# Tighter schedule for the x transposes, copies, down projections and x loads in the second half of the hyper-adapter kernel

A Trainium2 kernel in raw Bass, reviewed for correctness before it was run.

## The reference

~~~python
import numpy as np
import jax
import jax.numpy as jnp
def _softmax(x, axis=-1):
    return jax.nn.softmax(x, axis=axis)
def _gelu(x):
    return jax.nn.gelu(x, approximate=True)
def _silu(x):
    return jax.nn.silu(x)
def _sigmoid(x):
    return jax.nn.sigmoid(x)
def _layernorm(x, axis=-1, eps=1e-05):
    m = jnp.mean(x, axis=axis, keepdims=True)
    v = jnp.var(x, axis=axis, keepdims=True)
    return (x - m) / jnp.sqrt(v + eps)
def _scatter_add(tgt, idx, src, axis=0):
    return tgt.at[idx].add(src)
def _segment_sum(src, seg, n):
    return jax.ops.segment_sum(src, seg, n)
kernel_name = 'mk_cond_seq_d1_seqx_r2_d9a2a7'
def setup_inputs(seed: int=0):
    np.random.seed(seed)
    _w = jnp.asarray
    def _rec_inputs():
        import jax
        import jax.numpy as jnp
        _rk = jax.random.key(seed)
        x = -0.000125 + 0.9999 * jax.random.normal(jax.random.fold_in(_rk, 1), (4, 1024, 512), jnp.float32)
        _lenS = 1024 - jax.random.randint(jax.random.fold_in(_rk, 7), (4,), 0, max(1, 1024 // 4) + 1, jnp.int32)
        _lenS2 = 1024 - jax.random.randint(jax.random.fold_in(_rk, 8), (4,), 0, max(1, 1024 // 4) + 1, jnp.int32)
        cond_256 = 0.0061147 + 1.02565 * jax.random.normal(jax.random.fold_in(_rk, 11), (4, 128), jnp.float32)
        return (x, cond_256)
    x, cond_256 = _rec_inputs()
    def _L0_cond_setup():
        import jax, jax.numpy as jnp
        import numpy as np
        DIM = 512
        BN = 128
        H = 128
        DELTA_SCALE = 0.1
        key = jax.random.key(seed)
        ks = jax.random.split(key, 10)
        B, L = (16, 1024)
        def init(k, shape, fan_in):
            bound = 1.0 / np.sqrt(fan_in)
            return jax.random.uniform(k, shape, jnp.float32, -bound, bound)
        return {'x': jax.random.normal(ks[0], (B, L, DIM), jnp.float32), 'h_lang': jax.random.normal(ks[1], (B, H), jnp.float32), 'Wd': init(ks[2], (BN, DIM), DIM), 'bd': init(ks[3], (BN,), DIM), 'Wu': init(ks[4], (DIM, BN), BN), 'bu': init(ks[5], (DIM,), BN), 'Wdd': init(ks[6], (BN * DIM, H), H), 'bdd': init(ks[7], (BN * DIM,), H), 'Wdu': init(ks[8], (DIM * BN, H), H), 'bdu': init(ks[9], (DIM * BN,), H)}
    _L0_cond_all = _L0_cond_setup()
    _L0_cond_in = {k: v for k, v in _L0_cond_all.items() if k in ('Wd', 'bd', 'Wu', 'bu', 'Wdd', 'bdd', 'Wdu', 'bdu')}
    del _L0_cond_all
    return {'x': x, 'cond_256': cond_256, 'L0_cond_Wd': _L0_cond_in['Wd'], 'L0_cond_bd': _L0_cond_in['bd'], 'L0_cond_Wu': _L0_cond_in['Wu'], 'L0_cond_bu': _L0_cond_in['bu'], 'L0_cond_Wdd': _L0_cond_in['Wdd'], 'L0_cond_bdd': _L0_cond_in['bdd'], 'L0_cond_Wdu': _L0_cond_in['Wdu'], 'L0_cond_bdu': _L0_cond_in['bdu']}
def reference(x, cond_256, L0_cond_Wd, L0_cond_bd, L0_cond_Wu, L0_cond_bu, L0_cond_Wdd, L0_cond_bdd, L0_cond_Wdu, L0_cond_bdu):
    import jax
    import jax.numpy as jnp
    def _L0_cond_ref(x, h_lang, Wd, bd, Wu, bu, Wdd, bdd, Wdu, bdu):
        import jax, jax.numpy as jnp
        import numpy as np
        DIM = 512
        BN = 128
        H = 128
        DELTA_SCALE = 0.1
        B, L, D = x.shape
        dWd = ((h_lang @ Wdd.T + bdd) * DELTA_SCALE).reshape(B, BN, D)
        dWu = ((h_lang @ Wdu.T + bdu) * DELTA_SCALE).reshape(B, D, BN)
        Wd_b = Wd + dWd
        Wu_b = Wu + dWu
        down = jax.nn.relu(jnp.einsum('bld,bnd->bln', x, Wd_b) + bd)
        up = jnp.einsum('bln,bdn->bld', down, Wu_b) + bu
        return x + up
    x = _L0_cond_ref(x, cond_256, L0_cond_Wd, L0_cond_bd, L0_cond_Wu, L0_cond_bu, L0_cond_Wdd, L0_cond_bdd, L0_cond_Wdu, L0_cond_bdu)
    return x
_drawn_inputs = setup_inputs
def setup_inputs(seed=0):
    import zlib
    import numpy as np
    out = dict(_drawn_inputs(seed))
    spreads = {}
    factors = {'L0_cond_bd': 4.991}
    for name, (base, spread) in spreads.items():
        noise = np.random.default_rng([zlib.crc32(name.encode()), seed]).standard_normal(out[name].shape)
        drawn = base * np.exp(spread * noise) if base else spread * noise
        out[name] = jnp.asarray(drawn.astype(out[name].dtype))
    for name, factor in factors.items():
        out[name] = (out[name] * factor).astype(out[name].dtype)
    return out
~~~

## The kernel before

This version passed the check below.

~~~python
from contextlib import ExitStack
import concourse.bass as bass
from concourse import mybir
P = 128
QUAD = 32
B, L, D, N, H = 4, 1024, 512, 128, 128
DELTA_SCALE = 0.1
K = 16
CHUNK_ROWS = P * K
R = H // QUAD
Q = P // QUAD
COLS = K * QUAD
SLOTS = 4
CHUNKS = D * N // CHUNK_ROWS
GROUPS = CHUNKS // SLOTS
GROUP_CHUNKS_LOOPED = 2 * SLOTS
TURNS = CHUNKS // GROUP_CHUNKS_LOOPED
SQ = SLOTS * Q
PART = SQ * B
FILL = SLOTS * P + SQ * B
FILL_STEP = P + Q * B
W_RING = 4
C = D // P
I = L // P
UNIT_I = 2
DOWN_UNITS = B * I // UNIT_I
BATCH_UNITS = I // UNIT_I
BANK_C = 2
BANK_RING = 4
X_BANKS = DOWN_UNITS * C // BANK_C
HALF = D // 2
UP_I = 2
UP_UNITS = B * I // UP_I
X_TURN_AT = [t for t in range(DOWN_UNITS)]
X_COPY_AT = [t + 2 for t in X_TURN_AT]
DOWN_AT = [t + 3 for t in X_TURN_AT]
XT_RING = 3
UP_START = 19
UP_AT_A = {}
UP_AT_B = {}
_v = 0
for _t in range(UP_START, CHUNKS):
    if _t % 4 == 2 and _v < UP_UNITS:
        UP_AT_A[_t] = _v
        _v += 1
    if _v < UP_UNITS:
        UP_AT_B[_t] = _v
        _v += 1
assert _v == UP_UNITS
UP_LAG = 2
BU_AT = {v + 3: v for v in range(UP_UNITS)}
BU_DVE_UNITS = UP_UNITS // 2
BU_DVE_AT = CHUNKS - BU_DVE_UNITS // 2
X_PIECES = 2 * B
X_LOAD_AT = {0: 0, **{2 * h + 1: h for h in range(1, X_PIECES)}}
BOTH_FROM = 2
ONE_FROM = 22
def later(count, back):
    return not isinstance(count, int) or count >= back
def hyper_adapter(nc, x, cond, Wd, bd, Wu, bu, Wdd, bdd, Wdu, bdu, out):
    fp32, fp32r = mybir.dt.float32, mybir.dt.float32r
    ALU = mybir.AluOpType
    ACT = mybir.ActivationFunctionType
    wdd_chunks = Wdd.rearrange("(c p k) h -> c p (k h)", p=P, k=K)
    wdu_chunks = Wdu.rearrange("(c p k) h -> c p (k h)", p=P, k=K)
    x_rows = x.rearrange("b (p i) d -> b p i d", p=P)
    out_rows = out.rearrange("b (p i) d -> b p i d", p=P)
    ctx = ExitStack()
    with ctx:
        def sb(name, shape, dt=fp32):
            return ctx.enter_context(nc.sbuf_tensor(name, shape, dt))
        def pb(name, shape, dt=fp32):
            return ctx.enter_context(nc.psum_tensor(name, shape, dt))
        def sem(name):
            return ctx.enter_context(nc.semaphore(name))
        xs = sb("xs", [P, B, I, D])
        w = sb("w", [P, W_RING, K * H])
        tA = sb("tA", [P, 2, 2, COLS])
        tB = sb("tB", [P, 2, 2, COLS])
        hiA = sb("hiA", [P, 2, 2, COLS], fp32r)
        loA = sb("loA", [P, 2, 2, COLS], fp32r)
        hiB = sb("hiB", [P, 2, 2, COLS], fp32r)
        loB = sb("loB", [P, 2, 2, COLS], fp32r)
        g_rows = sb("g_rows", [P, 2, COLS])
        wd_b = sb("wd_b", [P, C, B, N])
        wu_b = sb("wu_b", [P, B, D])
        down = sb("down", [P, B, I, P])
        xt = sb("xt", [P, XT_RING, C, UNIT_I * P])
        base_u = sb("base_u", [P, D])
        st_split = sb("st_split", [P, R, FILL], fp32r)
        ident = sb("ident", [P, P])
        bu_all = sb("bu_all", [P, D])
        bd_col = sb("bd_col", [P, 1])
        h32 = sb("h32", [P, R, B])
        h_hi = sb("h_hi", [P, R, B], fp32r)
        h_lo = sb("h_lo", [P, R, B], fp32r)
        cond_rows = xt[0:B, 0, 0, 0:H].rearrange("b (r i) -> b r i", i=QUAD)
        cond_rep = xt[0:B, 0, 1:3, :].rearrange("b c (r q i) -> b (c r) q i", q=Q, i=QUAD)
        st_full = xs[:, B - 1, I - 3:I, :].rearrange("p i d -> p (i d)")[:, 0:2 * FILL].rearrange(
            "p (r z) -> p r z", z=FILL)
        base_d = xs[:, B - 1, I - 4, :].rearrange("p (c n) -> p c n", c=C)
        st_full2 = wd_b[:].rearrange("p c b n -> p (c b n)")[:, 0:FILL].rearrange(
            "p (r z) -> p r z", z=FILL)
        nat = [down[:, b, 0:C, :] for b in range(B)]
        wd_nat, bdd_nat, wu_nat, bdu_nat = nat
        acc = [pb(f"acc{n}", [P, COLS]) for n in range(2)]
        gt = pb("gt", [P, C, P])
        dn = pb("dn", [P, UNIT_I * P])
        bank = [pb(f"bank{n}", [P, UP_I * HALF]) for n in range(BANK_RING)]
        cond_loaded = sem("cond_loaded")
        base_d_loaded = sem("base_d_loaded")
        base_u_loaded = sem("base_u_loaded")
        w_loaded = [sem(f"w_loaded{n}") for n in range(W_RING)]
        x_loaded = [sem(f"x_loaded{h}") for h in range(X_PIECES)]
        ident_zeroed = sem("ident_zeroed")
        ident_ready = sem("ident_ready")
        stationaries_zeroed = sem("stationaries_zeroed")
        cond_spread = sem("cond_spread")
        cond_turned = sem("cond_turned")
        h_copied = sem("h_copied")
        full_ready = sem("full_ready")
        split_ready = sem("split_ready")
        base_summed = sem("base_summed")
        base_turned = sem("base_turned")
        base_ready = sem("base_ready")
        tA_ready = sem("tA_ready")
        tB_ready = sem("tB_ready")
        hiA_ready = sem("hiA_ready")
        hiB_ready = sem("hiB_ready")
        loA_ready = sem("loA_ready")
        loB_ready = sem("loB_ready")
        sumA_done = sem("sumA_done")
        sumB_done = sem("sumB_done")
        g_ready = sem("g_ready")
        g_turned = sem("g_turned")
        part1_added = sem("part1_added")
        group_added = sem("group_added")
        x_turned = sem("x_turned")
        x_copied = sem("x_copied")
        down_summed = sem("down_summed")
        down_ready = sem("down_ready")
        bu_added = sem("bu_added")
        bu_added_late = sem("bu_added_late")
        up_summed = sem("up_summed")
        unit_final = sem("unit_final")
        out_stored = sem("out_stored")
        block = ctx.enter_context(nc.Block())
        def place(st, part, q):
            v = st[QUAD * q:QUAD * (q + 1)].rearrange("p r (s z) -> p r s z", z=FILL_STEP)
            return v[:, :, :, part * PART + q * B:part * PART + (q + 1) * B]
        def unit_x(v):
            half, b, i0 = v // UP_UNITS, v % UP_UNITS // (I // UP_I), v % (I // UP_I) * UP_I
            return xs[:, b, i0:i0 + UP_I, half * HALF:(half + 1) * HALF]
        def unit_bu(v):
            half = v // UP_UNITS
            bu_half = bu_all[:, half * HALF:(half + 1) * HALF]
            return bu_half.unsqueeze(1).to_broadcast([P, UP_I, HALF])
        def spread(h, q, quarters):
            rows = h[QUAD * q:QUAD * (q + 1), 0:quarters]
            return rows.unsqueeze(2).to_broadcast([QUAD, quarters, SLOTS, B])
        @block.sync
        def _(sp):
            def load_chunk(c, chunk, slot):
                if later(c, W_RING):
                    sp.wait_ge(tA_ready, c - W_RING + 1)
                sp.dma_start(w[:, slot, :], chunk).then_inc(w_loaded[slot], 16)
            def load_x(h):
                i = slice(h % 2 * I // 2, (h % 2 + 1) * I // 2)
                sp.dma_start(xs[:, h // 2, i], x_rows[h // 2, :, i]).then_inc(x_loaded[h], 16)
            def turn(it):
                for u in range(GROUP_CHUNKS_LOOPED):
                    c = GROUP_CHUNKS_LOOPED * it + u
                    load_chunk(c, wdd_chunks[c], u % W_RING)
                    if u == 1 and isinstance(it, int):
                        load_base_d()
            def load_base_d():
                sp.dma_start(wd_nat, Wd.rearrange("n (c d) -> n c d", c=C)).then_inc(base_d_loaded, 16)
                sp.dma_start(bdd_nat, bdd.rearrange("(n c d) -> n c d", c=C, d=P)).then_inc(base_d_loaded, 16)
            def load_base_u():
                sp.dma_start(wu_nat, Wu.rearrange("(c d) n -> d c n", c=C)).then_inc(base_u_loaded, 16)
                sp.dma_start(bdu_nat, bdu.rearrange("(c d n) -> d c n", c=C, n=N)).then_inc(base_u_loaded, 16)
                sp.dma_start(bu_all[:], bu.rearrange("(o d) -> o d", o=1).to_broadcast([P, D])
                             ).then_inc(base_u_loaded, 16)
                sp.dma_start(bd_col[:], bd.rearrange("(p o) -> p o", o=1)).then_inc(base_u_loaded, 16)
            sp.dma_start(cond_rows, cond.rearrange("b (r i) -> b r i", i=QUAD)).then_inc(cond_loaded, 16)
            turn(0)
            with sp.Fori(1, TURNS) as it:
                turn(it)
            def store(v, units):
                half, b, i0 = v // UP_UNITS, v % UP_UNITS // (I // UP_I), v % (I // UP_I) * UP_I
                i0 -= (units - 1) * UP_I
                sp.wait_ge(unit_final, v + 1)
                sp.dma_start(out_rows[b, :, i0:i0 + units * UP_I, half * HALF:(half + 1) * HALF],
                             xs[:, b, i0:i0 + units * UP_I, half * HALF:(half + 1) * HALF]
                             ).then_inc(out_stored, 16)
            stores = 0
            at = {t: v for d in (UP_AT_A, UP_AT_B) for t, v in d.items() if v % 4 == 3}
            for t in range(CHUNKS):
                if t in X_LOAD_AT:
                    load_x(X_LOAD_AT[t])
                if t == 1:
                    load_base_u()
                load_chunk(CHUNKS + t, wdu_chunks[t], t % W_RING)
                if t - UP_LAG - W_RING - 1 in at:
                    store(at.pop(t - UP_LAG - W_RING - 1), 4)
                    stores += 1
            for t in sorted(at):
                store(at[t], 4)
                stores += 1
            for v in range(UP_UNITS + 1, 2 * UP_UNITS, 2):
                store(v, 2)
                stores += 1
            sp.wait_ge(out_stored, 16 * stores)
        @block.vector
        def _(dve):
            dve.wait_ge(cond_loaded, 16)
            nc.vector.tensor_copy(cond_rep, cond_rows.unsqueeze(2).to_broadcast([B, R, Q, QUAD])
                                  ).then_inc(cond_spread, 1)
            dve.wait_ge(cond_turned, 1)
            nc.vector.tensor_copy(h32[:], gt[:, 0, 0:R * B].rearrange("p (r b) -> p r b", b=B)
                                  ).then_inc(h_copied, 1)
            dve.wait_ge(h_copied, 1)
            nc.vector.tensor_copy(h_hi[:], h32[:]).then_inc(h_copied, 1)
            dve.wait_ge(h_copied, 2)
            nc.vector.tensor_tensor(h_lo[:], h32[:], h_hi[:].bitcast(fp32), ALU.subtract
                                    ).then_inc(h_copied, 1)
            dve.wait_ge(h_copied, 3)
            dve.wait_ge(stationaries_zeroed, 1)
            for q in range(Q):
                nc.vector.tensor_copy(place(st_full, 0, q), spread(h32, q, 2)).then_inc(full_ready, 1)
            def quarters(slot, r):
                chunk = w[:, slot, :].rearrange("p (k r h) -> p k r h", r=R, h=QUAD)
                return chunk[:, :, r:r + 2, :]
            def transpose_b(c, slot, loaded):
                dve.wait_ge(w_loaded[slot], loaded)
                if later(c, 2):
                    dve.wait_ge(loB_ready, c - 1)
                nc.vector.transpose(tB[:, slot % 2].rearrange("p r (k j) -> p k r j", j=QUAD),
                                    quarters(slot, 2)).then_inc(tB_ready, 1)
            def transpose_a(c, slot):
                if later(c, 2):
                    dve.wait_ge(sumA_done, c - 1)
                nc.vector.transpose(tA[:, slot % 2].rearrange("p r (k j) -> p k r j", j=QUAD),
                                    quarters(slot, 0)).then_inc(tA_ready, 1)
            def add_group(g, parts, base, total):
                dve.wait_ge(g_turned, g + 1)
                nc.vector.tensor_tensor(total, parts[1], base, ALU.add).then_inc(part1_added, 1)
                dve.wait_ge(part1_added, g + 1)
                nc.vector.tensor_tensor(total, parts[0], total, ALU.add).then_inc(group_added, 1)
            def turned_parts():
                v = gt[:].rearrange("p c (a s b) -> p c a s b", s=SQ, b=B)
                return [v[:, :, a] for a in range(2)]
            def add_down_group(g):
                n = bass.ds(g * SQ, SQ)
                total = wd_b[:, :, :, n].rearrange("p c b s -> p c s b")
                base = base_d[:, :, n].unsqueeze(3).to_broadcast([P, C, SQ, B])
                add_group(g, turned_parts(), base, total)
            def add_up_group(g):
                d = slice((g - GROUPS) * D // GROUPS, (g - GROUPS + 1) * D // GROUPS)
                total = wu_b[:, :, d].rearrange("p b (s c) -> p c s b", c=C)
                base = base_u[:, d].rearrange("p (s c) -> p c s", c=C)
                add_group(g, turned_parts(), base.unsqueeze(3).to_broadcast([P, C, SQ, B]), total)
            def turn(it):
                for u in range(GROUP_CHUNKS_LOOPED):
                    c = GROUP_CHUNKS_LOOPED * it + u
                    transpose_b(c, u % W_RING, 16 * (2 * it + u // W_RING + 1))
                    transpose_a(c, u % W_RING)
                    if u == 3 and isinstance(it, int):
                        dve.wait_ge(base_d_loaded, 16 * 2)
                        nc.vector.scalar_tensor_tensor(wd_nat, bdd_nat, DELTA_SCALE, wd_nat,
                                                       ALU.mult, ALU.add).then_inc(base_summed, 1)
                    if u == 3 and not isinstance(it, int):
                        add_down_group(2 * it - 1)
                    if u == SLOTS + 3:
                        if isinstance(it, int):
                            dve.wait_ge(base_ready, 1)
                        add_down_group(2 * it)
            turn(0)
            with dve.Fori(1, TURNS) as it:
                turn(it)
            def add_bu_late(n):
                dve.wait_ge(x_turned, X_BANKS)
                nc.vector.tensor_tensor(unit_x(UP_UNITS + n), unit_x(UP_UNITS + n),
                                        unit_bu(UP_UNITS + n), ALU.add).then_inc(bu_added_late, 1)
            def finish_unit(v):
                place = unit_x(v)
                if UP_UNITS <= v < UP_UNITS + BU_DVE_UNITS:
                    dve.wait_ge(bu_added_late, v - UP_UNITS + 1)
                else:
                    dve.wait_ge(bu_added, v + 1 if v < UP_UNITS else v + 1 - BU_DVE_UNITS)
                dve.wait_ge(up_summed, v + 1)
                nc.vector.tensor_tensor(place, bank[v % BANK_RING][:].rearrange("p (i d) -> p i d", d=HALF),
                                        place, ALU.add).then_inc(unit_final, 1)
            for t in range(CHUNKS):
                c = CHUNKS + t
                transpose_b(c, t % W_RING, 16 * (c // W_RING + 1))
                if BOTH_FROM < t <= ONE_FROM:
                    n = (t - 1) % 2
                    dve.wait_ge(hiA_ready, t - BOTH_FROM)
                    nc.vector.tensor_tensor(loA[:, n], tA[:, n], hiA[:, n].bitcast(fp32),
                                            ALU.subtract).then_inc(loA_ready, 1)
                transpose_a(c, t % W_RING)
                if t == 2:
                    dve.wait_ge(base_u_loaded, 16 * 4)
                    nc.vector.scalar_tensor_tensor(wu_nat, bdu_nat, DELTA_SCALE, wu_nat,
                                                   ALU.mult, ALU.add).then_inc(base_summed, 1)
                if t >= BU_DVE_AT:
                    add_bu_late(t - BU_DVE_AT)
                if t == 2 * SLOTS - 1:
                    dve.wait_ge(base_ready, 2)
                if t % SLOTS == 3:
                    g = c // SLOTS - 1
                    add_down_group(g) if g < GROUPS else add_up_group(g)
                for at in (UP_AT_A, UP_AT_B):
                    if t - UP_LAG in at:
                        finish_unit(at[t - UP_LAG])
            for n in range(CHUNKS - BU_DVE_AT, BU_DVE_UNITS):
                add_bu_late(n)
            for t in range(CHUNKS, CHUNKS + UP_LAG):
                if t == CHUNKS + UP_LAG - 1:
                    add_up_group(2 * GROUPS - 1)
                for at in (UP_AT_A, UP_AT_B):
                    if t - UP_LAG in at:
                        finish_unit(at[t - UP_LAG])
            for v in range(UP_UNITS, 2 * UP_UNITS):
                finish_unit(v)
        @block.scalar
        def _(act):
            act.wait_ge(stationaries_zeroed, 2)
            act.wait_ge(h_copied, 3)
            for q in range(Q):
                nc.scalar.activation(place(st_split, 0, q), spread(h_hi, q, R), ACT.Copy
                                     ).then_inc(split_ready, 1)
                nc.scalar.activation(place(st_split, 1, q), spread(h_lo, q, R), ACT.Copy
                                     ).then_inc(split_ready, 1)
            def round_b(c, slot):
                act.wait_ge(tB_ready, c + 1)
                if later(c, 2):
                    act.wait_ge(sumB_done, c - 1)
                nc.scalar.activation(hiB[:, slot % 2], tB[:, slot % 2], ACT.Copy).then_inc(hiB_ready, 1)
            def copy_group(g, n):
                act.wait_ge(sumA_done, SLOTS * (g + 1))
                act.wait_ge(sumB_done, SLOTS * (g + 1))
                if later(g, 2):
                    act.wait_ge(g_turned, g - 1)
                nc.scalar.activation(g_rows[:, n].rearrange("p (j k) -> p j k", k=K),
                                     acc[n][:].rearrange("p (k j) -> p j k", k=K),
                                     ACT.Copy, scale=DELTA_SCALE).then_inc(g_ready, 1)
            def turn(it):
                for u in range(GROUP_CHUNKS_LOOPED):
                    round_b(GROUP_CHUNKS_LOOPED * it + u, u)
                    if u == 1 and not isinstance(it, int):
                        copy_group(2 * it - 1, 1)
                    if u == 5 and isinstance(it, int):
                        act.wait_ge(base_turned, 1)
                        nc.scalar.activation(base_d[:], bank[0][:].rearrange("p (c n) -> p c n", c=C),
                                             ACT.Copy).then_inc(base_ready, 1)
                    if u == SLOTS + 1:
                        copy_group(2 * it, 0)
            turn(0)
            with act.Fori(1, TURNS) as it:
                turn(it)
            def copy_x(m):
                j, c0 = m // 2, m % 2 * BANK_C
                act.wait_ge(x_turned, m + 1)
                if j >= XT_RING:
                    act.wait_ge(down_summed, j - XT_RING + 1)
                nc.scalar.activation(xt[:, j % XT_RING, c0:c0 + BANK_C, :],
                                     bank[m % BANK_RING][:].rearrange("p (c l) -> p c l", c=BANK_C),
                                     ACT.Copy).then_inc(x_copied, 1)
            def copy_down(j):
                act.wait_ge(down_summed, j + 1)
                b, i0 = j // BATCH_UNITS, j % BATCH_UNITS * UNIT_I
                nc.scalar.activation(down[:, b, i0:i0 + UNIT_I, :],
                                     dn[:].rearrange("p (i l) -> p i l", i=UNIT_I),
                                     ACT.Relu, bias=bd_col[:]).then_inc(down_ready, 1)
            for t in range(CHUNKS):
                c = CHUNKS + t
                round_b(c, t)
                if t >= BOTH_FROM:
                    r = 0 if t < ONE_FROM else 1
                    act.wait_ge(tA_ready, c + 1)
                    act.wait_ge(sumA_done, c - 1)
                    nc.scalar.activation(hiA[:, t % 2, r:2], tA[:, t % 2, r:2], ACT.Copy
                                         ).then_inc(hiA_ready, 1)
                if t == SLOTS + 1:
                    act.wait_ge(base_turned, 2)
                    nc.scalar.activation(base_u[:], gt[:].rearrange("p c n -> p (c n)"), ACT.Copy
                                         ).then_inc(base_ready, 1)
                for j in range(DOWN_UNITS):
                    if X_COPY_AT[j] == t:
                        copy_x(2 * j)
                        copy_x(2 * j + 1)
                    if DOWN_AT[j] + 1 == t:
                        copy_down(j)
                if t == ONE_FROM - 1:
                    act.wait_ge(stationaries_zeroed, 3)
                    for q in range(Q):
                        nc.scalar.activation(place(st_full2, 0, q), spread(h32, q, 1), ACT.Copy
                                             ).then_inc(full_ready, 1)
                if t % SLOTS == 1:
                    g = c // SLOTS - 1
                    copy_group(g, g % 2)
            copy_group(2 * GROUPS - 1, 1)
        @block.gpsimd
        def _(pool):
            nc.gpsimd.memset(ident[:], 0.0).then_inc(ident_zeroed, 1)
            pool.wait_ge(ident_zeroed, 1)
            nc.gpsimd.affine_select(out=ident[:], in_=ident[:], compare_op=ALU.not_equal, fill=1.0,
                                    base=0, pattern=[[-1, P]], channel_multiplier=1
                                    ).then_inc(ident_ready, 1)
            nc.gpsimd.memset(st_full[:], 0.0).then_inc(stationaries_zeroed, 1)
            nc.gpsimd.memset(st_split[:].bitcast(fp32), 0.0).then_inc(stationaries_zeroed, 1)
            def rest_b(c, slot):
                pool.wait_ge(hiB_ready, c + 1)
                nc.gpsimd.tensor_tensor(loB[:, slot % 2], tB[:, slot % 2], hiB[:, slot % 2].bitcast(fp32),
                                        ALU.subtract).then_inc(loB_ready, 1)
            def turn(it):
                for u in range(GROUP_CHUNKS_LOOPED):
                    rest_b(GROUP_CHUNKS_LOOPED * it + u, u)
            turn(0)
            with pool.Fori(1, TURNS) as it:
                turn(it)
            def add_bu(v):
                nc.gpsimd.tensor_tensor(unit_x(v), unit_x(v), unit_bu(v), ALU.add).then_inc(bu_added, 1)
            for t in range(CHUNKS):
                rest_b(CHUNKS + t, t)
                if t >= ONE_FROM:
                    pool.wait_ge(hiA_ready, t - BOTH_FROM + 1)
                    nc.gpsimd.tensor_tensor(loA[:, t % 2, 1], tA[:, t % 2, 1],
                                            hiA[:, t % 2, 1].bitcast(fp32), ALU.subtract
                                            ).then_inc(loA_ready, 1)
                if t == ONE_FROM - 1:
                    pool.wait_ge(down_summed, DOWN_UNITS)
                    nc.gpsimd.memset(st_full2, 0.0).then_inc(stationaries_zeroed, 1)
                if t == 2:
                    pool.wait_ge(base_u_loaded, 16 * 4)
                if t in BU_AT:
                    pool.wait_ge(x_turned, 2 * (BU_AT[t] + 1))
                    add_bu(BU_AT[t])
            for v in range(UP_UNITS + BU_DVE_UNITS, 2 * UP_UNITS):
                add_bu(v)
        @block.tensor
        def _(pe):
            pe.wait_ge(cond_spread, 1)
            pe.wait_ge(ident_ready, 1)
            for r in range(R):
                last = nc.tensor.transpose(gt[:, 0, r * B:(r + 1) * B],
                                           cond_rep[:, r].rearrange("b q i -> b (q i)"), ident[0:B, 0:B])
            last.then_inc(cond_turned, 1)
            def stationary(st, r, s):
                return st[:, r, s * P:(s + 1) * P]
            def sum_a_full(c, u, a, st):
                s = u % SLOTS
                pe.wait_ge(tA_ready, c + 1)
                nc.tensor.matmul(a, stationary(st, 0, s), tA[:, u % 2, 0], start=s == 0, stop=False)
                nc.tensor.matmul(a, stationary(st, 1, s), tA[:, u % 2, 1], start=False, stop=False
                                 ).then_inc(sumA_done, 1)
            def add_split(a, moving, r, s, start=False, stop=False):
                return nc.tensor.matmul(a, stationary(st_split, r, s), moving, start=start, stop=stop)
            def sum_b(c, u, a, stop):
                s = u % SLOTS
                pe.wait_ge(hiB_ready, c + 1)
                add_split(a, hiB[:, u % 2, 0], 2, s)
                add_split(a, hiB[:, u % 2, 1], 3, s)
                pe.wait_ge(loB_ready, c + 1)
                add_split(a, loB[:, u % 2, 0], 2, s)
                add_split(a, loB[:, u % 2, 1], 3, s, stop=stop).then_inc(sumB_done, 1)
            def turn_group(g, n):
                pe.wait_ge(g_ready, g + 1)
                if later(g, 1):
                    pe.wait_ge(group_added, g)
                for k in range(C):
                    last = nc.tensor.transpose(gt[:, k], g_rows[:, n, k * P:(k + 1) * P], ident[:])
                last.then_inc(g_turned, 1)
            pe.wait_ge(full_ready, Q)
            def turn(it):
                for u in range(GROUP_CHUNKS_LOOPED):
                    c, s, n = GROUP_CHUNKS_LOOPED * it + u, u % SLOTS, u // SLOTS
                    if s == 0 and later(it, 1):
                        pe.wait_ge(g_ready, 2 * it + n - 1)
                    sum_a_full(c, u, acc[n][:], st_full)
                    if u == 0 and isinstance(it, int):
                        pe.wait_ge(split_ready, 2 * Q)
                    sum_b(c, u, acc[n][:], stop=s == SLOTS - 1)
                    if u == 4 and isinstance(it, int):
                        pe.wait_ge(base_summed, 1)
                        for k in range(C):
                            last = nc.tensor.transpose(bank[0][:, k * P:(k + 1) * P], wd_nat[:, k], ident[:])
                        last.then_inc(base_turned, 1)
                    if u == 1 and not isinstance(it, int):
                        turn_group(2 * it - 1, 1)
                    if u == SLOTS + 1:
                        turn_group(2 * it, 0)
            turn(0)
            with pe.Fori(1, TURNS) as it:
                turn(it)
            def turn_x(m):
                j, c0 = m // 2, m % 2 * BANK_C
                b, i0 = j // BATCH_UNITS, j % BATCH_UNITS * UNIT_I
                pe.wait_ge(x_loaded[(b * I + i0) * X_PIECES // (B * I)], 16)
                if m >= BANK_RING:
                    pe.wait_ge(x_copied, m - BANK_RING + 1)
                for n, (c, i) in enumerate((c, i) for c in range(c0, c0 + BANK_C) for i in range(UNIT_I)):
                    last = nc.tensor.transpose(bank[m % BANK_RING][:, n * P:(n + 1) * P],
                                               xs[:, b, i0 + i, c * P:(c + 1) * P], ident[:])
                last.then_inc(x_turned, 1)
            def down_unit(j):
                pe.wait_ge(group_added, GROUPS)
                pe.wait_ge(x_copied, 2 * (j + 1))
                if j >= 1:
                    pe.wait_ge(down_ready, j)
                for c in range(C):
                    last = nc.tensor.matmul(dn[:], wd_b[:, c, j // BATCH_UNITS], xt[:, j % XT_RING, c],
                                            start=c == 0, stop=c == C - 1)
                last.then_inc(down_summed, 1)
            def up_unit(v):
                half, b, i0 = v // UP_UNITS, v % UP_UNITS // (I // UP_I), v % (I // UP_I) * UP_I
                pe.wait_ge(group_added, GROUPS + (half + 1) * GROUPS // 2)
                pe.wait_ge(down_ready, (b * I + i0 + UP_I) // UNIT_I)
                if v == 0:
                    pe.wait_ge(x_copied, X_BANKS)
                if v >= BANK_RING:
                    pe.wait_ge(unit_final, v - BANK_RING + 1)
                for i in range(UP_I):
                    last = nc.tensor.matmul(bank[v % BANK_RING][:, i * HALF:(i + 1) * HALF],
                                            down[:, b, i0 + i], wu_b[:, b, half * HALF:(half + 1) * HALF],
                                            start=True, stop=True)
                last.then_inc(up_summed, 1)
            for t in range(CHUNKS):
                c, s, n = CHUNKS + t, t % SLOTS, t // SLOTS % 2
                if s == 0:
                    pe.wait_ge(g_ready, c // SLOTS - 1)
                pe.wait_ge(tA_ready, c + 1)
                both = BOTH_FROM <= t < ONE_FROM
                if both:
                    pe.wait_ge(hiA_ready, t - BOTH_FROM + 1)
                    add_split(acc[n][:], hiA[:, t % 2, 0], 0, s, start=s == 0)
                    add_split(acc[n][:], hiA[:, t % 2, 1], 1, s)
                    pe.wait_ge(loA_ready, t - BOTH_FROM + 1)
                    add_split(acc[n][:], loA[:, t % 2, 0], 0, s)
                    add_split(acc[n][:], loA[:, t % 2, 1], 1, s).then_inc(sumA_done, 1)
                elif t < BOTH_FROM:
                    sum_a_full(c, t, acc[n][:], st_full)
                else:
                    if t == ONE_FROM:
                        pe.wait_ge(full_ready, 2 * Q)
                    pe.wait_ge(tA_ready, c + 1)
                    nc.tensor.matmul(acc[n][:], stationary(st_full2, 0, s), tA[:, t % 2, 0],
                                     start=s == 0, stop=False)
                x_units = [j for j in range(DOWN_UNITS) if X_TURN_AT[j] == t]
                down_units = [j for j in range(DOWN_UNITS) if DOWN_AT[j] == t]
                if x_units:
                    turn_x(2 * x_units[0])
                if down_units:
                    down_unit(down_units[0])
                if len(x_units) > 1:
                    turn_x(2 * x_units[0] + 1)
                if t in UP_AT_A:
                    up_unit(UP_AT_A[t])
                if s == 1:
                    g = c // SLOTS - 1
                    if t == SLOTS + 1:
                        pe.wait_ge(base_ready, 2)
                    turn_group(g, g % 2)
                sum_b(c, t, acc[n][:], stop=s == SLOTS - 1 and t < ONE_FROM)
                if t >= ONE_FROM:
                    pe.wait_ge(hiA_ready, t - BOTH_FROM + 1)
                    add_split(acc[n][:], hiA[:, t % 2, 1], 1, s)
                    pe.wait_ge(loA_ready, t - BOTH_FROM + 1)
                    add_split(acc[n][:], loA[:, t % 2, 1], 1, s, stop=s == SLOTS - 1
                              ).then_inc(sumA_done, 1)
                if len(x_units) == 1:
                    turn_x(2 * x_units[0] + 1)
                if len(x_units) > 1:
                    turn_x(2 * x_units[1])
                if len(down_units) > 1:
                    down_unit(down_units[1])
                if len(x_units) > 1:
                    turn_x(2 * x_units[1] + 1)
                if t in UP_AT_B:
                    up_unit(UP_AT_B[t])
                if t == SLOTS:
                    pe.wait_ge(base_summed, 2)
                    pe.wait_ge(group_added, GROUPS)
                    for k in range(C):
                        last = nc.tensor.transpose(gt[:, k], wu_nat[:, k], ident[:])
                    last.then_inc(base_turned, 1)
            turn_group(2 * GROUPS - 1, 1)
            for v in range(UP_UNITS, 2 * UP_UNITS):
                up_unit(v)
_INS = ['x', 'cond_256', 'L0_cond_Wd', 'L0_cond_bd', 'L0_cond_Wu', 'L0_cond_bu',
        'L0_cond_Wdd', 'L0_cond_bdd', 'L0_cond_Wdu', 'L0_cond_bdu']
_OUTS = [((B, L, D), 'float32')]
def kernel(**inputs):
    import numpy as _np
    import concourse.bacc as _bacc
    from concourse import mybir as _mybir
    from concourse.bass_utils import run_bass_kernel_spmd as _run
    nc = _bacc.Bacc("TRN2", target_bir_lowering=False, num_devices=1)
    arrays, args = {}, []
    for name in _INS:
        a = _np.ascontiguousarray(inputs[name])
        arrays[f"in_{name}_dram"] = a
        args.append(nc.dram_tensor(f"in_{name}_dram", a.shape, _mybir.dt.from_np(a.dtype), kind="ExternalInput").ap())
    for i, (shape, dtype) in enumerate(_OUTS):
        dt = _mybir.dt.from_np(_np.dtype(dtype))
        args.append(nc.dram_tensor(f"out_{i}_dram", shape, dt, kind="ExternalOutput").ap())
    hyper_adapter(nc, *args)
    r = _run(nc, [arrays], core_ids=[0])
    return r.results[0]["out_0_dram"]
~~~

## The change

The change compresses the pipeline that transposes x, copies the result to SBUF and runs the down projection. Sixteen units now start over turns 0 to 12 instead of 0 to 15, with two units in turns 6, 8 and 10. The copy and down tables still follow at two and three turns after each transpose, and the x pieces are loaded earlier so that each arrives before its first use. The tail of the phase should free the tensor and scalar engines sooner.

~~~diff
--- before.py
+++ after.py
@@ -30,9 +30,9 @@
 X_BANKS = DOWN_UNITS * C // BANK_C
 HALF = D // 2
 UP_I = 2
 UP_UNITS = B * I // UP_I
-X_TURN_AT = [t for t in range(DOWN_UNITS)]
+X_TURN_AT = [0,1,2,3,4,5,6,6,7,8,8,9,10,10,11,12]
 X_COPY_AT = [t + 2 for t in X_TURN_AT]
 DOWN_AT = [t + 3 for t in X_TURN_AT]
 XT_RING = 3
 UP_START = 19
@@ -51,9 +51,9 @@
 BU_AT = {v + 3: v for v in range(UP_UNITS)}
 BU_DVE_UNITS = UP_UNITS // 2
 BU_DVE_AT = CHUNKS - BU_DVE_UNITS // 2
 X_PIECES = 2 * B
-X_LOAD_AT = {0: 0, **{2 * h + 1: h for h in range(1, X_PIECES)}}
+X_LOAD_AT = {0:0,2:1,4:2,5:3,6:4,8:5,9:6,11:7}
 BOTH_FROM = 2
 ONE_FROM = 22
 def later(count, back):
     return not isinstance(count, int) or count >= back
~~~

## The check

The check is the build for the chip, then a run in the instruction-level simulator with its race detector on. The run must end, and the outputs must be finite and agree with the reference within bounds. The ways it can end:

A. it passes
B. a data race: two accesses to the same memory (SBUF, PSUM or DRAM) that nothing orders, a PSUM bank conflict among them
C. a semaphore race: a wait that different increments can meet, or an increment or clear that is not ordered with a wait and can change what the wait sees
D. deadlock or hang: instructions wait on each other for ever, whether the build finds the cycle, the simulator stops, or the run times out
E. NaN or inf turns up in an output or on the way
F. wrong values: finite, but they differ from the reference by more than the check allows
G. a read of memory that was never written or still holds another tile's data, or an access out of bounds
H. the build refuses the kernel: no space, an operand or instruction that the hardware rules do not allow, or a check of the builder such as low-precision accumulation
I. the chip stops the program with an error

## The review, before the run

**New tables.** `X_TURN_AT` places units by turn as 0:0, 1:1, 2:2, 3:3, 4:4, 5:5, 6:{6,7}, 7:8, 8:{9,10}, 9:11, 10:{12,13}, 11:14, 12:15. ACT copies unit j at turn+2 and runs `copy_down(j)` at turn+4. PE runs `down_unit(j)` at turn+3.

**x loads against transposes.** Unit j needs piece j//2.
- The pairs (load turn, first transpose) are 0/0, 2/2, 4/4, 5/6, 6/7, 8/8, 9/10 and 11/11.
- SP issues `load_x` before that turn's weight chunk, so none is late.
- Each piece has its own semaphore.

**Piece 7 over `st_full` and `base_d`.** Both live in `xs[:, 3, 4:8]`.
- At SP turn 11 the preceding `load_chunk(42)` has waited for `tA_ready >= 39`, which is the turn 6 transpose.
- DVE reached it after `add_down_group(7)` at turn 3, whose read of `base_d` is closed by the `part1_added` wait.
- It also follows `sumA_done >= 37`, which covers the last `sum_a_full` at turn 1. Safe.

**`wu_nat`/`bdu_nat` over `down`.** Batch 2 of `down` is first written by `copy_down(8)`, whose `down_summed` wait follows the PE transposes of turn 4. Safe.

**`add_bu`.** It waits `x_turned >= 2*(v+1)`. The transposes still go in order of m, and none is later than before. Safe.

**Bank ring and `xt` ring.** `turn_x(m)` waits `x_copied >= m - 3`, so unit j needs the copies of unit j-2. `copy_x` of unit j waits `down_summed >= j - 2`. Every reuse is guarded, so the risk is not a race but whether the waits can all be met in program order.

**Order of waits, turn by turn.**
- Before, unit j-2 was copied in ACT turn t when unit j was transposed in PE turn t. The `copy_down` ahead of it in that ACT turn needed only a down unit from PE turn t-1.
- Turn 6, unit 6: it needs the copies of unit 4 (ACT turn 6), behind `copy_down(2)`, which needs the down unit of PE turn 5. Fine.
- Turn 6, unit 7: it needs the copies of unit 5 (ACT turn 7), behind `copy_down(3)`. That needs `down_unit(3)`, which PE issued earlier in turn 6. Fine.
- Turn 7, unit 8: PE runs `turn_x(2 * x_units[0])`, that is `turn_x(16)`, before `down_unit(down_units[0])`, that is `down_unit(4)`. `turn_x(16)` waits `x_copied >= 13`.
- Units 0 to 5 supply twelve increments by the end of ACT turn 7. The thirteenth is `copy_x(12)` of unit 6, in ACT turn 8.
- ACT turn 8 walks j upwards. It reaches j=4 first, since `DOWN_AT[4] + 1 == 8`, and executes `act.wait_ge(down_summed, 5)` before j=6.
- `down_summed` is 4 after PE turns 3 to 6. The fifth increment comes only from `down_unit(4)`, which sits behind `turn_x(16)` in the PE stream.

PE therefore waits for ACT's `copy_x(12)`. ACT's earlier `copy_down(4)` waits for PE's `down_unit(4)`, which follows the blocked transpose. Both streams wait in program order, and no other engine increments either semaphore. It is an unsatisfiable set of waits, the first hang cause in the Trainium skill's "Debugging Trainium Hangs".

**Can the rest reach this point?** ACT turn 8 gets through `round_b` and `hiA`: they need DVE turn 8 and the sums of PE turn 6, all available. DVE's `add_up_group(8)` in turn 7 needs `turn_group(8)` from PE turn 5 and `base_ready` 2 from ACT turn 5. Nothing breaks earlier.

**Untouched.** Shapes, dtypes, start/stop flags, PSUM allocation and the split arithmetic are as in the passing version, so build rules and numerics carry over.

The least trustworthy place is PE turn 7, where `turn_x(16)` precedes `down_unit(4)`.

A 2%, B 2%, C 0.5%, D 94%, E 0.3%, F 0.4%, G 0.4%, H 0.3%, I 0.1%

Forecast: D

## The result

The version deadlocked.

~~~text
DeadlockException: Deadlock detected!
simulate(): machine quiescent with 28 timeline(s) still parked — deadlock:
  core 0 I-1321: parked on SemWait { wait: SyncWait { sync_type: semaphore, id: 129, ant_name: Some("hiB_ready"), wait_mode: sem_ge_imm, wait_value: Some(42), wait_reg: None }, receive_overhead_ns: 35 }
  core 0 I-1323: parked on DeviceAcquire { device: Engine { engine: Pool, component: WAIT_STAGE }, role: OTHER, parts: DeviceParts { mask: 65535, mode: 0 } }
  core 0 I-1325: parked on DeviceAcquire { device: Engine { engine: Pool, component: WAIT_STAGE }, role: OTHER, parts: DeviceParts { mask: 65535, mode: 0 } }
  core 0 I-1327: parked on DeviceAcquire { device: Engine { engine: Pool, component: WAIT_STAGE }, role: OTHER, parts: DeviceParts { mask: 65535, mode: 0 } }
  core 0 I-1329: parked on DeviceAcquire { device: Engine { engine: Pool, component: WAIT_STAGE }, role: OTHER, parts: DeviceParts { mask: 65535, mode: 0 } }
  core 0 I-1331: parked on DeviceAcquire { device: Engine { engine: Pool, component: WAIT_STAGE }, role: OTHER, parts: DeviceParts { mask: 65535, mode: 0 } }
  core 0 I-1333: parked on DeviceAcquire { device: Engine { engine: Pool, component: WAIT_STAGE }, role: OTHER, parts: DeviceParts { mask: 65535, mode: 0 } }
  core 0 I-1335: parked on DeviceAcquire { device: Engine { engine: Pool, component: WAIT_STAGE }, role: OTHER, parts: DeviceParts { mask: 65535, mode: 0 } }
  core 0 I-1337: parked on DeviceAcquire { device: Engine { engine: Pool, component: WAIT_STAGE }, role: OTHER, parts: DeviceParts { mask: 65535, mode: 0 } }
  core 0 I-1345: parked on DeviceAcquire { device: Engine { engine: Pool, component: ISSUE_QUEUE }, role: OTHER, parts: DeviceParts { mask: 65535, mode: 0 } }
  core 0 I-1859: parked on DeviceAcquire { device: Engine { engine: PE, component: WAIT_STAGE }, role: OTHER, parts: DeviceParts { mask: 65535, mode: 0 } }
  core 0 I-1859: parked on SemWait { wait: SyncWait { sync_type: semaphore, id: 139, ant_name: Some("x_copied"), wait_mode: sem_ge_imm, wait_value: Some(13), wait_reg: None }, receive_overhead_ns: 29 }
  core 0 I-185: parked on SemWait { wait: SyncWait { sync_type: semaphore, id: 126, ant_name: Some("tA_ready"), wait_mode: sem_ge_imm, wait_value: Some(43), wait_reg: None }, receive_overhead_ns: 0 }
  core 0 I-1860: parked on DeviceAcquire { device: Engine { engine: PE, component: WAIT_STAGE }, role: OTHER, parts: DeviceParts { mask: 65535, mode: 0 } }
  core 0 I-1861: parked on DeviceAcquire { device: Engine { engine: PE, c
~~~

## The repair

A later version passed the same check. Against the failing version:

~~~diff
--- before.py
+++ after.py
@@ -32,8 +32,8 @@
 UP_I = 2
 UP_UNITS = B * I // UP_I
 X_TURN_AT = [0,1,2,3,4,5,6,6,7,8,8,9,10,10,11,12]
-X_COPY_AT = [t + 2 for t in X_TURN_AT]
-DOWN_AT = [t + 3 for t in X_TURN_AT]
+X_COPY_AT = [t + 1 for t in X_TURN_AT]
+DOWN_AT = [max(3, t + 2) for t in X_TURN_AT]
 XT_RING = 3
 UP_START = 19
 UP_AT_A = {}
@@ -166,6 +166,8 @@
                 sp.dma_start(w[:, slot, :], chunk).then_inc(w_loaded[slot], 16)
             def load_x(h):
                 i = slice(h % 2 * I // 2, (h % 2 + 1) * I // 2)
+                if h == X_PIECES - 1:
+                    sp.wait_ge(group_added, GROUPS)
                 sp.dma_start(xs[:, h // 2, i], x_rows[h // 2, :, i]).then_inc(x_loaded[h], 16)
             def turn(it):
                 for u in range(GROUP_CHUNKS_LOOPED):
~~~

## Which parts matter

Each of these was run through the same check:

- only the part of the repair at lines 35 to 36 (from `X_COPY_AT = [t + 2 for t in X_TURN_AT]`) of the failing version: passed the check
- only the part of the repair at lines 169 to 169 (from `sp.dma_start(xs[:, h // 2, i], x_rows[h // 2, :, i]).then_inc(x_loaded`) of the failing version: deadlocked, as before

## Why

**The fault.** The new `X_TURN_AT = [0,1,2,3,4,5,6,6,7,8,8,9,10,10,11,12]` puts units 6 and 7 both in turn 6. The copies still follow two turns later (`X_COPY_AT = [t + 2 for t in X_TURN_AT]`) and the down units three turns later. `BANK_RING = 4` holds the transposes of two units, so a transpose of unit j must wait for the copies of unit j-2.

With one unit per turn, unit j-2 was copied in the same turn number in which unit j was transposed. After the change unit 8 is transposed in turn 7, but unit 6 is copied in ACT turn 8. PE turn 7 now depends on ACT turn 8.

**PE stream, turn 7.** `x_units` is [8] and `down_units` is [4]. In code order `turn_x(2 * x_units[0])`, which is `turn_x(16)`, comes before `down_unit(down_units[0])`, which is `down_unit(4)`. `turn_x(16)` executes `pe.wait_ge(x_copied, m - BANK_RING + 1)`, so it waits for 13. Units 0 to 5 give twelve increments by ACT turn 7. The thirteenth is `copy_x(12)`.

**ACT stream, turn 8.** After `round_b` and the `hiA` copy, the loop over j meets j=4 first, because `DOWN_AT[4] + 1` is 8. `copy_down(4)` waits for `down_summed` 5. Only at j=6 does it reach `copy_x(12)`.

**The cycle.** PE at `turn_x(16)` waits for `copy_x(12)`, which lies behind `copy_down(4)` on ACT. `copy_down(4)` waits for `down_unit(4)`, which lies behind `turn_x(16)` on PE. No other engine increments either semaphore.

**The message.** PE is parked on `x_copied` with `wait_value: Some(13)`, which is this wait. The Pool wait for `hiB_ready` 42 is `rest_b(41)` of turn 9: ACT had finished `round_b(40)` of turn 8 and nothing of turn 9. The wait for `tA_ready` 43 fits `load_chunk(46)`, since 46 - 4 + 1 = 43. DVE stops in turn 10 because its `loA` subtract needs `hiA_ready` 8, and ACT has given 7. The Pool and `tA_ready` waits are consequences. The printed text breaks off before any ACT or DVE entry, so ACT's wait for `down_summed` 5 and DVE's stop in turn 10 are deduced from the code.

**The repair.** The new lines 35 to 36 alone passed the check.
- Unit 6 is now copied in ACT turn 7, and `down_unit(4)` moves to PE turn 6.
- In ACT turn 7, `copy_down(4)` therefore waits for a down unit of an earlier PE turn. `copy_x(12)` can run, and PE turn 7 gets its thirteenth increment.
- No wait was removed or weakened. The program order changed so that the waits can be met, so this is a cure.

The wait `sp.wait_ge(group_added, GROUPS)` before the last x piece has nothing to do with the deadlock. Alone it deadlocked as before, and the table change passed without it with the race detector on. `X_TURN_AT` and `X_LOAD_AT` stay as in the failing version.

**Not settled.** The two table lines were not run apart. By tracing, moving only `DOWN_AT` would leave a cycle: `copy_x(12)` would sit in ACT turn 8 behind `copy_down(5)`, whose `down_unit(5)` would sit in PE turn 7 behind `turn_x(16)` (not run). Whether moving only `X_COPY_AT` would pass was not run.

## On a chip

It would hang on a chip too: the tensor and scalar engines would each wait for a semaphore increment that stands behind the other's blocked wait, and the execute would time out. This rests on the order of the waits in the code and on the Trainium skill's "Debugging Trainium Hangs", which gives an unsatisfiable set of semaphore waits as a cause of kernel hangs; no chip run is shown.

## The review in hindsight

The review was right, and the tool's `x_copied` wait for 13 is the number it worked out. The deciding step was to stop at "Every reuse is guarded, so the risk is not a race but whether the waits can all be met in program order" and then to walk PE and ACT turn by turn.

It placed `turn_x(16)` before `down_unit(4)` in PE turn 7, and `copy_down(4)` before `copy_x(12)` in ACT turn 8. It first compared this with the old table, where "The `copy_down` ahead of it in that ACT turn needed only a down unit from PE turn t-1", which shows what the doubled turn broke. It also checked that both engines could reach that point.

Its finding that x piece 7 over `st_full` and `base_d` was already safe agrees with the run in which the table lines alone passed.

## What to carry to other kernels

When a schedule table packs two units into one turn while a buffer ring and fixed lags stay the same, recompute for each reuse which turn of the other engine frees the slot. Then list what stands ahead of the freeing instruction in its stream, above all where that turn is the waiter's own or a later one, and see whether any of it needs, directly or through other waits, work that stands behind the waiter. A ring in which every reuse is guarded by a wait can still deadlock, so check program order as well as counts.
